# A change to a kernel

A Trainium2 kernel in raw Bass. Each change is traced through the code before it is run; then its result is given, and at the end why.

## The inputs

From the reference program:

~~~python
kernel_name = 'mk_prb_d1_jaxref_r8_6bbae1'
~~~

The reference program's inputs, by name, type and shape:

~~~text
L0_attn_x: float32 [32, 256, 128]
L0_attn_Wq: float32 [128, 128]
L0_attn_Wk: float32 [128, 128]
L0_attn_Wv: float32 [128, 128]
L0_attn_Wo: float32 [128, 128]
L0_ffn_ln1_w: float32 [128]
L0_ffn_ln1_b: float32 [128]
L0_ffn_in_proj_w: float32 [384, 128]
L0_ffn_in_proj_b: float32 [384]
L0_ffn_out_proj_w: float32 [128, 128]
L0_ffn_out_proj_b: float32 [128]
L0_ffn_ln2_w: float32 [128]
L0_ffn_ln2_b: float32 [128]
L0_ffn_router_w: float32 [8, 128]
L0_ffn_w1: float32 [8, 128, 256]
L0_ffn_w2: float32 [8, 256, 128]
~~~

## The kernel

This version passes the check below. Parts that the changes do not touch are left out, as marked.

~~~python
from contextlib import ExitStack
import concourse.bass as bass
from concourse import mybir
F32 = mybir.dt.float32
BF16 = mybir.dt.bfloat16
F16 = mybir.dt.float16
U32 = mybir.dt.uint32
I32 = mybir.dt.int32
ALU = mybir.AluOpType
ACT = mybir.ActivationFunctionType
AX = mybir.AxisListType
P = 128
NB, NS, E = 32, 256, 128
H = 16
D = E // H
EPS = 1e-5
ST = NS // P
FEAT = D + 1
ROWS = 32
# ... lines 20 to 38 left out
SEQ = 32
GPOS = TILES * QUAD
GROUPS = NS // GPOS
TOK = TILES * P
NE, FF = 8, 256
FC = FF // P
# ... lines 45 to 49 left out
SUBS = BLK // P
FULL = TOPK * NB * NS // BLK
BLOCKS = FULL + NE
CAP = NB * NS + BLK
XROWS = NE * (CAP + BLK)
ROWW = E + 1
W2_AT = 2 * FF
BIAS_AT = W2_AT + 2 * FC * E
WROW = BIAS_AT + 2 * FC
XBUFS, YBUFS = 6, 3
SPARE_AT = 8 * QUAD * FEAT + QUAD
def positive(count):
    return not isinstance(count, int) or count > 0
def present(b):
    if not isinstance(b, int):
        return (True,) * 5
    return tuple(0 <= b + d < NB for d in range(-1, 4))
def rest_steps(eng, step, first=0):
    for b in range(first, 3):
        step(b, b % 2)
    with eng.Fori(0, NB // 2 - 4) as i:
        step(2 * i + 3, 1)
        step(2 * i + 4, 0)
    for b in range(NB - 5, NB + 1):
        step(b, b % 2)
def row_head(i):
    return i ^ 1
def leading(b, p, h):
    prev, cur, nxt, prep, norm = present(b)
    if h + LEAD < H:
        return nxt, b + 1, 1 - p, h + LEAD
    return prep, b + 2, p, h + LEAD - H
def group_present(g):
    if not isinstance(g, int):
# ... lines 84 to 95 stand in the diff
class Own:
    def __init__(self):
        self.count = 0
    def next(self):
        self.count += 1
        return self.count
def attention_and_experts_kernel(nc, x, Wq, Wk, Wv, Wo, ln1_w, ln1_b, in_w_t, in_b, out_w_t, out_b,
                                 ln2_w, ln2_b, router_t, w1, w2, out):
    ctx = ExitStack()
    with ctx:
        def sb(name, shape, dt=F32):
            return ctx.enter_context(nc.sbuf_tensor(name, shape, dt))
        def sem(name):
            return ctx.enter_context(nc.semaphore(name))
        out_base = nc.dram_tensor("out_base", (NB, NS, E), F32).ap()
        token_rows = nc.dram_tensor("token_rows", (XROWS, ROWW), U32).ap()
        expert_out = nc.dram_tensor("expert_out", (XROWS, E), U32).ap()
        weight_rows = nc.dram_tensor("weight_rows", (NE * P, WROW // 2), U32).ap()
        places = nc.dram_tensor("places", (QUAD, NB, NS // QUAD * TOPK), U32).ap()
        bank = [ctx.enter_context(nc.psum_tensor(f"bank{i}", [P, 512], F32)) for i in range(8)]
        row_scores = bank[0:3]
        col_scores = bank[3:5]
        pv_bank = bank[5]
        misc = bank[6:8]
        quad_scores, seq_bank, head_bank, tail_bank = bank[0:4], bank[4:6], bank[6], bank[7]
        turn_bank, up_bank, down_bank = misc, bank[3:5], bank[0:2]
        ident = sb("ident", [P, P])
        identh = sb("identh", [P, P], F16)
        wqk = sb("wqk", [P, 2, H, D])
        wqk_raw = sb("wqk_raw", [P, 2, H, D])
        wqk_mean = sb("wqk_mean", [P, 2 * H])
        wqk_sq = sb("wqk_sq", [P, 2 * E])
        norm = sb("norm", [P, 2])
        root = sb("root", [P, 2])
# ... lines 130 to 152 left out
        stack = [sb(f"stack{p}", [P, 2, ST, H, ROWS], F16) for p in range(2)]
        flat = "p a g k -> p (a g) k"
        parts = [t[:].rearrange("p a s h k -> p (a s h) k") for t in stack]
        slots = [t[:, :, :, :, 0:SHIFT].rearrange("p a s h (m k) -> p a (s h) m k", k=FEAT) for t in stack]
# ... lines 157 to 176 left out
        w1_sb = sb("w1_sb", [P, NE, FF])
# ... lines 178 to 181 left out
        causal = sb("causal", [P, H, SEQ], BF16)
        index8 = sb("index8", [P, TILES, NE])
        below = sb("below", [P, P], BF16)
        onesb = sb("onesb", [P, P], BF16)
# ... lines 186 to 232 left out
        w1_scale = sb("w1_scale", [P, 1])
        ln2w_abs = sb("ln2w_abs", [P, 1])
        up_scale = sb("up_scale", [P, 1])
        wts = sb("wts", [P, NE, WROW], F16)
# ... lines 237 to 262 left out
        s_ident = sem("s_ident")
        s_pool = sem("s_pool")
        s_setup = sem("s_setup")
        s_vones = sem("s_vones")
        s_zeroed = sem("s_zeroed")
        s_bvw = sem("s_bvw")
        s_dve = sem("s_dve")
# ... lines 270 to 312 left out
        s_masks = sem("s_masks")
# ... lines 314 to 370 left out
        def _(pool):
# ... lines 372 to 378 left out
            pool.memset(ones[:], 1.0).then_inc(s_ident, 1)
# ... lines 380 to 384 left out
            pool.tensor_copy(identh[:], ident[:]).then_inc(s_ident, 1)
            def attention_scales():
                pool.wait_ge(s_norm, 1)
                pool.tensor_tensor(root[:], norm[:], halves[:], ALU.pow)
                pool.tensor_tensor(unroot[:], norm[:], minus_half[:, 0:2], ALU.pow).then_inc(s_root, 1)
# ... lines 390 to 399 left out
            def features_squares(n):
# ... lines 401 to 403 left out
                if isinstance(n, int) and n == 0:
                    pool.wait_ge(s_zeroed, 1)
# ... lines 406 to 422 left out
            def features_low(p):
                for a in range(2):
                    pool.tensor_copy(slots[p][:, a, :, 1 + a, :], slots[p][:, a, :, 0, :])
                for a in range(2):
                    ins = pool.tensor_tensor(slots[p][:, a, :, 2 - a, :], feat[:, a], slots[p][:, a, :, 0, :],
                                             ALU.subtract)
# ... lines 429 to 465 left out
            def group_step(g, r):
                p = r % 2
                late, tail, head, norm, ahead = group_present(g)
# ... lines 469 to 474 left out
                if isinstance(g, int) and g == GROUPS - 2:
                    scale_x(0)
                if tail:
# ... lines 478 to 480 left out
                if isinstance(g, int) and g == GROUPS - 2:
# ... lines 482 to 487 left out
                if tail:
                    add_x(g, r)
                    if isinstance(g, int) and g == GROUPS - 1:
# ... lines 491 to 525 left out
            def step(b, p):
                prev, cur, nxt, prep, norm = present(b)
                own.count = 0
                pool.sem_clear(s_pool)
                early = isinstance(b, int) and b <= 0
                second = isinstance(b, int) and b == 1
                if norm:
                    scale_x(b + 3)
                if second:
                    gather(1 - p, 1, 0)
                    gather(1 - p, 1, 1)
                if cur and not early:
                    gather_ready(b, p)
                    gather(p, 0, 0)
                if second:
                    gather(p, 0, 1)
                if prev:
                    add_selected(b - 1, 1 - p)
                if prep and not early and not second:
                    features_low(p)
                if cur and not early and not second:
                    gather(p, 0, 1)
                if norm:
                    features_squares(b + 3)
                if cur and not early:
                    gather(p, 1, 0)
                if norm:
                    features_high(1 - p)
                if early:
                    features_low(1 - p)
                if cur and early:
                    gather_ready(b, p)
                    gather(p, 0, 0)
                    gather(p, 0, 1)
                if cur and not early:
                    gather(p, 1, 1)
            def masks():
                pool.memset(onesb[:], 1.0)
# ... lines 564 to 579 left out
                pool.memset(causal[0:SEQ], 0.0).then_inc(s_pool, 1)
                pool.wait_ge(s_pool, own.next())
                pool.affine_select(out=causal[0:SEQ], in_=causal[0:SEQ], compare_op=ALU.is_ge, fill=MASKED,
# ... lines 583 to 588 left out
                ins.then_inc(s_ident, 1)
# ... lines 590 to 596 left out
            step(-1, 1)
            store_blocks()
            rest_steps(pool, step)
        @block.tensor
        def _(pe):
            def mm(o, l, r, start=True, stop=True):
                return pe.matmul(o, l, r, start=start, stop=stop, skip_group_check=True)
            def half16(m):
                return misc[m][:].bitcast(F16)
            def xn_transposes(n, p):
                pe.wait_ge(s_xn, n + 1)
                if isinstance(n, int) and n == 0:
                    pe.wait_ge(s_vexp, GROUPS)
# ... lines 610 to 614 left out
            def project_qk(n, p):
# ... lines 616 to 619 left out
                for st in range(ST):
                    ins = mm(out[:, st], xnT[p][:, st * P:(st + 1) * P], wqk[:].rearrange("p a h d -> p a (h d)"))
                ins.then_inc(s_qk_ps, 1)
            def project_v(n, p):
                for st in range(ST):
                    ins = mm(misc[1][:, st * P:(st + 1) * P], xnT[p][:, st * P:(st + 1) * P], wv[:])
                ins.then_inc(s_v_ps, 1)
            def stack_transposes(n, p, k):
                m = half16(0).rearrange("p (a g s t) -> p a g s t", a=2, g=HALF, s=ST)
                if k == 0:
                    pe.wait_ge(s_stack, n + 1)
                    if isinstance(n, int) and n == 0:
                        pe.wait_ge(s_zeroed, 1)
                for a in range(2):
                    for g in range(HALF):
                        for st in range(ST):
                            h = TILE_ROWS * (HALF * k + g)
                            ins = pe.transpose(m[:, a, g, st], stack[p][:, a, st, h:h + TILE_ROWS, :].rearrange(
                                "p h k -> p (h k)"), identh[:])
# ... lines 639 to 649 left out
            def row_pass(n, p, i, st):
                rows, q = head_rows(row_head(i))
                ins = mm(row_scores[i % 3][:, st * NS:(st + 1) * NS],
# ... lines 653 to 660 left out
            def col_pass(b, p, h, tc):
                rows, q = head_rows(h)
                ins = mm(col_scores[h % 2][:, tc * NS:(tc + 1) * NS],
# ... lines 664 to 666 left out
            def pv(b, p, g):
# ... lines 668 to 671 left out
                for tc in range(ST):
                    for j in range(4):
                        h = 4 * g + j
                        c = SLOT + BLOCK * h - SLOT * side
                        ins = mm(pv_bank[32 * j:32 * j + BLOCK, u * NS:(u + 1) * NS],
# ... lines 677 to 692 left out
            def project_out(b, p):
# ... lines 694 to 698 left out
                for st in range(ST):
                    to = misc[0][:, st * P:(st + 1) * P]
                    mm(to, oT_all[:, st * P:(st + 1) * P], wo[:], stop=False)
                    mm(to, ident[:], base_t[p][:, st], start=False, stop=False)
                    ins = mm(to, ident[:], ysel[p][:, 0, st], start=False)
                ins.then_inc(s_pr_ps, 1)
            def shift_transposes(n, k):
                pe.wait_ge(s_shift[k], n + 1)
                for st in range(ST):
                    ins = pe.transpose(half16(1)[0:SROWS, st * P:(st + 1) * P],
                                       shift[k][:, st].rearrange("p j r g -> p (j r g)"), identh[:])
                ins.then_inc(s_sht_ps[k], 1)
            def hn_transposes(n):
                pe.wait_ge(s_gxh, n + 1)
                if isinstance(n, int) and n == 0:
                    pe.wait_ge(s_group, 16 * 8)
                    pe.wait_ge(s_ident, 2)
# ... lines 716 to 720 left out
            def causal_q(n):
                pe.wait_ge(s_hn, n + 1)
                mm(head_bank[:], in_wT[:, 0:E], hnT[:]).then_inc(s_gq_ps, 1)
            def causal_k(n):
                pe.wait_ge(s_gq, n + 1)
                mm(head_bank[:], in_wT[:, E:2 * E], hnT[:]).then_inc(s_gk_ps, 1)
            def causal_v(n):
                for k in range(2):
                    pe.wait_ge(s_kexp[k], n + 1)
                for t in range(TILES):
                    ins = mm(head_bank[:, t * P:(t + 1) * P], hnT[:, t * P:(t + 1) * P], in_wT[:, 2 * E:3 * E])
                ins.then_inc(s_gv_ps, 1)
            def causal_scores(n):
                for k in range(2):
                    pe.wait_ge(s_kexp[k], n + 1)
                for r in range(QUAD):
# ... lines 737 to 739 left out
                    mm(quad_scores[r][:], seq_eye[part].rearrange("k q s -> k (q s)"),
                       causal[part].rearrange("k h t -> k (h t)"), stop=False)
                for t in range(TILES):
                    for q in range(QUAD):
                        c = t * P + q * SEQ
                        for r in range(QUAD):
                            part = slice(r * SEQ, (r + 1) * SEQ)
                            ins = mm(quad_scores[r][q * SEQ:(q + 1) * SEQ, t * P:(t + 1) * P],
# ... lines 748 to 751 left out
            def causal_pv(n):
# ... lines 753 to 758 left out
                if isinstance(n, int) and n == 1:
                    pe.wait_ge(s_setup, 2)
                for h in range(H):
                    c = (h % 8) * QUAD * FEAT
                    for t in range(TILES):
                        ins = mm(seq_bank[h // 8][t * SEQ:(t + 1) * SEQ, c:c + QUAD * FEAT],
# ... lines 765 to 768 left out
            def merged_transposes(n):
# ... lines 770 to 772 left out
                    pe.wait_ge(s_spot, n)
                else:
                    pe.wait_ge(s_setup, 1)
                for q in range(QUAD):
                    ins = pe.transpose(tail_bank[:, q * P:(q + 1) * P], so_nat[:, q].rearrange("p h d -> p (h d)"),
                                       ident[:])
                ins.then_inc(s_a_ps, 1)
            def causal_out(n):
                pe.wait_ge(s_a, n + 1)
                for t in range(TILES):
                    mm(tail_bank[:, t * P:(t + 1) * P], aT[:, t].rearrange("p n s -> p (n s)"), out_wT[:], stop=False)
                    ins = mm(tail_bank[:, t * P:(t + 1) * P], ident[:], ob_row[:], start=False)
                ins.then_inc(s_pj_ps, 1)
            def h2_transposes(n, p):
                pe.wait_ge(s_h2s, n + 1)
                for t in range(TILES):
                    ins = pe.transpose(tail_bank[:, t * P:(t + 1) * P], rows[p][:, 0, t, 0:E], ident[:])
                ins.then_inc(s_h2_ps, 1)
            def router_logits(n):
                pe.wait_ge(s_h2, n + 1)
                for t in range(TILES):
                    ins = mm(tail_bank[:, t * NE:(t + 1) * NE], hn2T[:, t * P:(t + 1) * P], router[:])
                ins.then_inc(s_lg_ps, 1)
            def ranks(n):
                pe.wait_ge(s_pick, n + 1)
                mm(tail_bank[:, 0:(COLS + 1) * NE], below[:], pick[:].rearrange("p j e -> p (j e)"), stop=False)
                for j in range(COLS):
                    ins = mm(tail_bank[:, (j + 1) * NE:(COLS + 1) * NE].rearrange("p (j e) -> p j e", e=NE), onesb[:],
                             pick[:, j:j + 1, :].broadcast_to([P, COLS - j, NE]), start=False, stop=(j == COLS - 1))
                ins.then_inc(s_rank, 1)
            def group_step(g, r):
                p = r % 2
                late, tail, head, norm, ahead = group_present(g)
                if head:
# ... lines 807 to 817 stand in the diff
                    ranks(g - 1)
                if head:
                    causal_scores(g + 1)
                if tail:
                    merged_transposes(g)
                if head:
# ... lines 824 to 839 stand in the diff
                if tail:
                    keep_warm(g, 4)
                if isinstance(g, int) and g == GROUPS - 1:
                    project_qk(1, 1)
                if tail:
                    h2_transposes(g, p)
                if isinstance(g, int) and g == GROUPS - 2:
                    project_qk(0, 0)
                if isinstance(g, int) and g == GROUPS:
                    for i in range(LEAD):
                        row_ready(0, i)
                        for st in range(ST):
                            row_pass(0, 0, i, st)
# ... lines 853 to 858 stand in the diff
                pe.wait_ge(s_masks, 1)
                mm(tail_bank[:, 2 * E:3 * E], bv_wide[:], out_wT[:])
                pe.wait_ge(s_centred, 1)
                mm(tail_bank[:, 0:2 * E], ones[:], wqk_sq[:]).then_inc(s_norm_ps, 1)
            def expert_biases():
                pe.wait_ge(s_bvw, 1)
                mm(seq_bank[0][:, SPARE_AT:SPARE_AT + 1], ones[:], w1_max[:])
                for e in range(NE):
                    for c in range(FC):
                        j = SPARE_AT + 1 + e * FC + c
                        ins = mm(seq_bank[0][:, j:j + 1], w1_sb[:, e, c * P:(c + 1) * P], ln2b[:, 0:1])
                ins.then_inc(s_bv_ps, 1)
            def turn(i):
                pe.wait_ge(s_bx[i % XBUFS], 32 * (i // XBUFS + 1))
                if i >= 2:
                    pe.wait_ge(s_turned, i - 1)
                for st in range(SUBS):
                    ins = pe.transpose(turn_bank[i % 2][:, st * P:(st + 1) * P], xrow[i % XBUFS][:, st, 0:E], ident[:])
                ins.then_inc(s_turn_ps, 1)
            def expert_up(i):
                pe.wait_ge(s_turned, i + 1)
                w, x = wrow[i % XBUFS], turned[i % 2]
                for c in range(FC):
                    if i >= 1:
                        pe.wait_ge(s_mid, FC * (i - 1) + c + 1)
                    hi, lo = slice(c * P, (c + 1) * P), slice(FF + c * P, FF + (c + 1) * P)
                    mm(up_bank[c][:], w[:, lo], x[:, 0, :], stop=False)
                    mm(up_bank[c][:], w[:, hi], x[:, 1, :], start=False, stop=False)
                    mm(up_bank[c][:], w[:, hi], x[:, 0, :], start=False).then_inc(s_up, 1)
            def expert_down(i):
                pe.wait_ge(s_mid, FC * (i + 1))
                if i >= 2:
                    pe.wait_ge(s_y, i - 1)
                w2 = wrow[i % XBUFS][:, W2_AT:BIAS_AT].bitcast(F32)
                for st in range(SUBS):
                    for c in range(FC):
                        ins = mm(down_bank[i % 2][:, st * P:(st + 1) * P], hmid[i % 2][c][:, st * P:(st + 1) * P],
                                 w2[:, c * E:(c + 1) * E], start=(c == 0), stop=(c == FC - 1))
                ins.then_inc(s_down, 1)
            def blocks():
                pe.wait_ge(s_spot, GROUPS)
                pe.wait_ge(s_zeroed, 2)
                pe.wait_ge(s_half[0], 2)
                pe.wait_ge(s_feat, 3)
                pe.wait_ge(s_sht[1], 1)
                pe.wait_ge(s_max, H + LEAD)
                turn(0)
                for i in range(BLOCKS):
                    expert_up(i)
                    if i + 1 < BLOCKS:
                        turn(i + 1)
# ... lines 910 to 915 stand in the diff
                for h in range(H):
                    if cur:
                        col_ready(b, h)
                    rows, n, q, i = leading(b, p, h)
                    if rows:
                        row_ready(n, i)
                    for half in range(ST):
                        if cur:
                            col_pass(b, p, h, half)
                        if rows:
                            row_pass(n, q, i, half)
                    if h == PE_AT["half1"] and nxt:
                        if isinstance(b, int) and b < 2:
                            pe.wait_ge(s_half[0], b + 2)
                        else:
                            pe.wait_ge(s_z, b - 1)
                        stack_transposes(b + 1, 1 - p, 1)
                    if h == PE_AT["out"] and prev:
                        if nxt:
                            pe.wait_ge(s_half[1], b + 2)
                        else:
                            pe.wait_ge(s_z, b - 1)
                        out_transposes(b - 1)
                    if h == PE_AT["merge"] and prev:
                        merge_transposes(b - 1)
                    if h == PE_AT["half0"] and prep:
                        if prev:
                            pe.wait_ge(s_oa, b)
                        elif nxt:
                            pe.wait_ge(s_half[1], b + 2)
                        stack_transposes(b + 2, p, 0)
                    if h == PE_AT["project"] and prev:
                        if prep:
# ... lines 949 to 959 left out
                    if h == PE_AT["x"] and norm:
# ... lines 961 to 965 left out
                    if h == PE_AT["qk"] and norm:
                        project_qk(b + 3, 1 - p)
                    if h == PE_AT["shift1"] and nxt:
                        if norm:
# ... lines 970 to 979 left out
            step(-1, 1)
            blocks()
            rest_steps(pe, step)
        @block.vector
        def _(dve):
            own = Own()
            def attention_setup():
# ... lines 987 to 991 left out
                dve.tensor_tensor(wqk[:].rearrange("p a h d -> p (a h) d"),
                                  wqk_raw[:].rearrange("p a h d -> p (a h) d"),
                                  wqk_mean[:].unsqueeze(2).broadcast_to([P, 2 * H, D]),
                                  ALU.subtract).then_inc(s_dve, 1)
# ... lines 996 to 998 left out
            def attention_norms():
                dve.wait_ge(s_norm_ps, 1)
                dve.tensor_tensor(ob_row[:], tail_bank[:, 2 * E:3 * E], ob_raw[:], ALU.add)
                dve.tensor_reduce(norm[:], tail_bank[:, 0:2 * E].rearrange("p (a e) -> p a e", a=2), AX.X,
                                  ALU.max).then_inc(s_setup, 1)
                dve.wait_ge(s_setup, 1)
                dve.tensor_scalar(norm[:], norm[:], float(E), 1.0e-30, ALU.mult, ALU.add).then_inc(s_norm, 1)
# ... lines 1006 to 1043 left out
            def take_max(n, i):
# ... lines 1045 to 1048 left out
                dve.tensor_reduce(rowmin[h // 8][:, :, h % TILE_ROWS, h // TILE_ROWS % HALF],
                                  row_scores[i % 3][:].rearrange("p (s t) -> p s t", s=ST),
                                  AX.X, ALU.max, negate=True).then_inc(s_max, 1)
            def split_shift(n, k):
# ... lines 1053 to 1057 left out
                dve.scalar_tensor_tensor(out=shift[k][:, :, 1].rearrange("p s r g -> p s (r g)"),
                                         in0=rowmin[k][:].rearrange("p s r g -> p s (r g)"), scalar=1.0 / UNIT,
                                         in1=shift[k][:, :, 0].rearrange("p s r g -> p s (r g)"),
                                         op0=ALU.mult, op1=ALU.subtract).then_inc(s_shift[k], 1)
# ... lines 1062 to 1086 left out
            def score_maxima(n, r):
# ... lines 1088 to 1093 left out
                dve.tensor_tensor(sdiff[:, r], ps, smax[:, r, :].unsqueeze(2).broadcast_to([P, H, SEQ]),
                                  ALU.subtract).then_inc(s_sdiff[r], 1)
# ... lines 1096 to 1101 left out
            def causal_normalise(n, k):
                dve.wait_ge(s_spv, 2 * n + k + 1)
                src = seq_bank[k][:, 0:8 * QUAD * FEAT].rearrange("p (h n c) -> p n h c", h=8, n=QUAD)
# ... lines 1105 to 1133 left out
            def choose_values(n):
# ... lines 1135 to 1143 left out
                dve.tensor_tensor(ldiff[:], top[:], top[:, :, 0:1].broadcast_to([P, TILES, NE]),
                                  ALU.subtract).then_inc(s_top, 1)
# ... lines 1146 to 1160 left out
                dve.tensor_reduce(lsum[:], lexp[:], AX.X, ALU.add)
                dve.wait_ge(s_rank, n + 1)
                dve.tensor_tensor(spot[:], tail_bank[:, 0:COLS * NE].rearrange("p (j e) -> p j e", e=NE),
                                  base[:].unsqueeze(1).broadcast_to([P, COLS, NE]), ALU.add).then_inc(s_dve, 1)
                dve.wait_ge(s_dve, own.next())
                dve.reciprocal(lsum[:], lsum[:])
                dve.tensor_tensor(base[:], base[:], tail_bank[:, COLS * NE:(COLS + 1) * NE], ALU.add)
                dve.tensor_tensor(spot[:], spot[:], pick[:, 0:COLS, :], ALU.mult).then_inc(s_dve, 1)
                dve.wait_ge(s_dve, own.next())
                dve.tensor_tensor(rows[p][:, :, :, E].rearrange("p k t -> p t k"),
                                  lexp[:, :, 0:TOPK], lsum[:].unsqueeze(2).broadcast_to([P, TILES, TOPK]), ALU.mult)
                dve.tensor_reduce(spotf[:], spot[:], AX.X, ALU.add).then_inc(s_dve, 1)
                dve.wait_ge(s_dve, own.next())
                if positive(n * 32 - 32 * p):
                    dve.wait_ge(s_placed[p], n * 8 - 8 * p)
                dve.tensor_copy(spots[p][:].rearrange("p (t k) -> p k t", k=TOPK),
                                spotf[:].rearrange("p (k t) -> p k t", k=TOPK)).then_inc(s_spot, 1)
            def group_step(g, r):
                p = r % 2
                late, tail, head, norm, ahead = group_present(g)
                own.count = 0
                dve.sem_clear(s_dve)
                if tail:
                    score_maxima(g, 1)
                    block_transposes(g, 0)
                if late:
                    make_x1(g - 1, 1 - p)
                    x1_statistics(g - 1)
                if tail:
                    score_maxima(g, 2)
                if isinstance(g, int) and GROUPS - 2 <= g < GROUPS:
                    x_statistics(g + 2 - GROUPS, g % 2)
                if norm:
# ... lines 1194 to 1203 stand in the diff
                    for r in range(1, QUAD):
                        block_transposes(g, r)
                if isinstance(g, int) and g == GROUPS:
                    block_numbers()
                    half_out(0, 0, 0)
                if late:
                    choose_values(g - 1)
                    choose_experts(g - 1)
                if tail:
                    causal_normalise(g, 0)
                if late:
# ... lines 1215 to 1220 stand in the diff
                    group_setup()
# ... lines 1222 to 1229 stand in the diff
                for r in range(1, QUAD):
                    dve.tensor_copy(causal[r * SEQ:(r + 1) * SEQ], causal[0:SEQ])
                    dve.tensor_copy(seq_eye[r * SEQ:(r + 1) * SEQ], seq_eye[0:SEQ])
                dve.memset(pick[:, COLS, :], 0.0)
                dve.tensor_copy(base[:], expert_at[:])
                dve.tensor_scalar(ln2w_top[:], ln2w[:], 1.0 / H2_TOP, None, ALU.mult)
                dve.tensor_copy(bv_wide[:], in_bT[:, 2:3].broadcast_to([P, P]))
                dve.tensor_scalar(ln2w_abs[:], ln2w[:], -1.0, None, ALU.mult)
                dve.tensor_reduce(quad_mask[:], head_mask[:].rearrange("p (r j) -> p j r", r=QUAD), AX.X,
                                  ALU.add).then_inc(s_dve, 1)
                dve.wait_ge(s_dve, own.next())
                dve.tensor_scalar(head_bias[:], quad_mask[:], in_bT[:, 1:2], None, ALU.mult)
                dve.tensor_tensor(ln2w_abs[:], ln2w_abs[:], ln2w[:], ALU.max).then_inc(s_masks, 1)
            def weight_maximum():
                dve.wait_ge(s_masks, 1)
                dve.wait_ge(s_dma_w1, 16)
                dve.tensor_reduce(w1_max[:], w1_sb[:].rearrange("p e f -> p (e f)"), AX.X, ALU.max)
                dve.tensor_reduce(w1_scale[:], w1_sb[:].rearrange("p e f -> p (e f)"), AX.X, ALU.min).then_inc(s_dve, 1)
                dve.wait_ge(s_dve, own.next())
                dve.tensor_scalar(w1_scale[:], w1_scale[:], -1.0, None, ALU.mult).then_inc(s_dve, 1)
                dve.wait_ge(s_dve, own.next())
                dve.tensor_tensor(w1_max[:], w1_max[:], w1_scale[:], ALU.max).then_inc(s_dve, 1)
                dve.wait_ge(s_dve, own.next())
                dve.tensor_scalar(w1_max[:], w1_max[:], ln2w_abs[:, 0:1], None, ALU.mult).then_inc(s_bvw, 1)
            def bias_columns():
                dve.wait_ge(s_bv_ps, 1)
                dve.tensor_copy(wts[:, :, BIAS_AT:WROW].bitcast(F32),
# ... lines 1257 to 1273 stand in the diff
                k = 1
                while k < FULL:
                    m = min(k, FULL - k)
                    dve.tensor_scalar(number[:, k:k + m], number[:, 0:m], float(k), None, ALU.add).then_inc(s_dve, 1)
                    dve.wait_ge(s_dve, own.next())
                    k += m
                dve.tensor_scalar(first_row[:], number[:], float(BLK), None, ALU.mult)
                dve.tensor_scalar(row_end[:], number[:], float(BLK), float(BLK), ALU.mult, ALU.add).then_inc(s_dve, 1)
                dve.wait_ge(s_dve, own.next())
            def block_table():
                own.count = 0
                dve.sem_clear(s_dve)
                dve.tensor_tensor(count[:], base[0:1, :], expert_at[0:1, :], ALU.subtract).then_inc(s_dve, 1)
                dve.wait_ge(s_dve, own.next())
                most = NB * NS // BLK
                dve.tensor_tensor(started[:], count[:].unsqueeze(2).broadcast_to([1, NE, most]),
                                  row_end[:, 0:most].unsqueeze(1).broadcast_to([1, NE, most]), ALU.is_ge)
                dve.tensor_scalar(tail_row[:], count[:], -float(BLK), 0.0, ALU.add, ALU.max).then_inc(s_dve, 1)
                dve.wait_ge(s_dve, own.next())
                dve.tensor_reduce(filled[:], started[:], AX.X, ALU.add)
                dve.tensor_tensor(tail_row[:], tail_row[:], expert_at[0:1, :], ALU.add).then_inc(s_dve, 1)
                dve.wait_ge(s_dve, own.next())
                dve.tensor_scalar(jump[:], filled[:], -float(BLK), float(CAP), ALU.mult, ALU.add)
                dve.tensor_copy(tail_at[:], tail_row[:])
                last = filled
                for k in range(3):
                    d = 1 << k
                    dve.tensor_copy(ends[k][:, 0:d], last[:, 0:d])
                    dve.tensor_tensor(ends[k][:, d:NE], last[:, d:NE], last[:, 0:NE - d], ALU.add).then_inc(s_dve, 1)
                    dve.wait_ge(s_dve, own.next())
                    last = ends[k]
                dve.tensor_tensor(past[:], number[:].unsqueeze(2).broadcast_to([1, FULL, NE]),
                                  last[:].unsqueeze(1).broadcast_to([1, FULL, NE]), ALU.is_ge).then_inc(s_dve, 1)
# ... lines 1307 to 1318 left out
            def turn_out(i):
# ... lines 1320 to 1324 left out
                dve.tensor_tensor(turned[i % 2][:, 1, :], turn_bank[i % 2][:], turned[i % 2][:, 0, :],
                                  ALU.subtract).then_inc(s_turned, 1)
# ... lines 1327 to 1343 left out
            def step(b, p):
                prev, cur, nxt, prep, norm = present(b)
                own.count = 0
                dve.sem_clear(s_dve)
                for h in range(H):
                    if h == DVE_AT["half1"] and nxt:
                        half_out(b + 1, 1 - p, 1)
                    if h == DVE_AT["out"] and prev:
                        normalise_out(b - 1)
                    if h == DVE_AT["half0"] and prep:
                        half_out(b + 2, p, 0)
                    if h == DVE_AT["statistics"] and norm:
                        x_statistics(b + 3, 1 - p)
                    if h == DVE_AT["shift1"] and nxt:
                        split_shift(b + 1, 1)
                    rows, n, q, i = leading(b, p, h)
                    if rows:
                        take_max(n, i)
                    if h == DVE_AT["shift0"] and nxt:
                        split_shift(b + 1, 0)
            def zero():
# ... lines 1365 to 1367 left out
                for t in stack:
# ... lines 1369 to 1377 left out
                for t in stack:
                    ins = dve.memset(t[:, 1, :, :, SHIFT:SHIFT + SPARTS], UNIT)
                ins.then_inc(s_zeroed, 1)
                dve.wait_ge(s_zeroed, 1)
# ... lines 1382 to 1386 left out
            dve.memset(pv_bank[:], 0.0).then_inc(s_zeroed, 1)
            step(-1, 1)
            blocks()
            rest_steps(dve, step)
        @block.scalar
        def _(act):
# ... lines 1393 to 1427 left out
            def v_out(n, p):
                act.wait_ge(s_v_ps, n + 1)
                if isinstance(n, int) and n == 0:
                    act.wait_ge(s_zeroed, 1)
# ... lines 1432 to 1460 left out
            def expand_k(n, k):
                act.wait_ge(s_gk_ps, n + 1)
                if isinstance(n, int) and n == 0:
                    act.wait_ge(s_masks, 1)
# ... lines 1465 to 1532 left out
            def group_step(g, r):
                p = r % 2
                late, tail, head, norm, ahead = group_present(g)
                if late:
                    second_rows(g - 1, 1 - p)
                if isinstance(g, int) and g == GROUPS - 1:
                    normalise_x(1, 1)
                if norm:
                    centred_rows(g + 2, (r + 2) % 4)
                if tail:
# ... lines 1543 to 1546 left out
                if norm:
# ... lines 1548 to 1551 left out
                if isinstance(g, int) and g == GROUPS - 2:
                    normalise_x(0, 0)
                if isinstance(g, int) and g == GROUPS - 1:
                    x_out(1, 1)
                if tail:
                    normalise_x1(g, p)
                if isinstance(g, int) and g == GROUPS - 2:
                    x_out(0, 0)
                if isinstance(g, int) and g == GROUPS - 1:
                    features(1)
                if norm:
# ... lines 1563 to 1565 left out
                if tail:
# ... lines 1567 to 1569 left out
                if isinstance(g, int) and g == GROUPS - 2:
                    features(0)
                if norm:
                    expand_k(g + 2, 0)
                    expand_k(g + 2, 1)
                if tail:
# ... lines 1576 to 1587 left out
            def step(b, p):
                prev, cur, nxt, prep, norm = present(b)
                for h in range(H):
                    if cur:
                        probabilities(b, h)
                    if h == ACT_AT["normalise"] and norm:
                        normalise_x(b + 3, 1 - p)
                    if h == ACT_AT["copy_out"] and prev:
                        copy_out(b - 1)
                    if h == ACT_AT["features"] and norm:
                        features(b + 3)
                    if h == ACT_AT["shift1"] and cur and not (isinstance(b, int) and b == 0):
                        shift_out(b, 1)
                    if h == ACT_AT["v"] and nxt:
                        v_out(b + 1, 1 - p)
                    if h == ACT_AT["merged"] and prev:
                        merged_out(b - 1)
                    if h == ACT_AT["output"] and prev:
                        take_output(b - 1, 1 - p)
                    if h == ACT_AT["shift0"] and nxt:
                        shift_out(b + 1, 0)
                    if h == ACT_AT["x"] and norm:
                        x_out(b + 3, 1 - p)
# ... lines 1611 to 1613 left out
            step(-1, 1)
            shift_out(0, 1)
            blocks()
            rest_steps(act, step)
        @block.sync
        def _(sp):
# ... lines 1620 to 1633 left out
                        sp.dma_start(place[p][:, st], places[:, b].rearrange("q (s m k) -> s m q k", s=ST, k=TOPK)[st]
                                     ).then_inc(s_placein[p], 16)
            def load_base(b, p):
                if positive(b - 1):
                    sp.wait_ge(s_pr_ps, b - 1)
                sp.dma_start(base_t[p][:], out_base[b].rearrange("(s p) e -> p s e", p=P)).then_inc(s_based[p], 16)
            def store_out(b, p):
                sp.wait_ge(s_z, b + 1)
                sp.dma_start(out[b].rearrange("(s p) e -> p s e", p=P), z_out[p][:]).then_inc(s_out[p], 16)
            def token(a, n, q):
                return a.rearrange("b (g t q) e -> g q b t e", t=TILES, q=QUAD)[n, q]
            def load_x_group(n, r):
                if positive(n - 3):
                    sp.wait_ge(s_acc, n - 3)
                for q in range(QUAD):
                    sp.dma_start(xg[r][q * SEQ:(q + 1) * SEQ], token(x, n, q)).then_inc(s_xg[r], 16)
            def store_base(n, p):
                sp.wait_ge(s_acc, n + 1)
                for q in range(QUAD):
                    sp.dma_start(token(out_base, n, q), acc[p][q * SEQ:(q + 1) * SEQ]).then_inc(s_accd[p], 16)
            def store_places(n, p):
                sp.wait_ge(s_spot, n + 1)
                with nc.allow_non_contiguous_dma(reason="a token's places, by position"):
                    sp.dma_start(places.rearrange("q b (g c) -> g (q b) c", c=COLS)[n], spots[p][:]).then_inc(s_placed[p], 16)
            def group_step(g, r):
                p = r % 2
                late, tail, head, norm, ahead = group_present(g)
                if ahead:
                    load_x_group(g + 3, (r + 3) % 4)
                if isinstance(g, int) and g == -3:
                    load_group_weights()
                if isinstance(g, int) and g == -2:
                    load_weights()
                if isinstance(g, int) and g == -1:
# ... lines 1668 to 1674 stand in the diff
                    store_places(g - 1, 1 - p)
                if tail:
                    store_base(g, p)
            def load_group_weights():
                with nc.allow_non_contiguous_dma(reason="the biases, once"):
                    for dst, src in ((in_wT[:], in_w_t), (in_bT[:], in_b.rearrange("(c p) -> p c", p=P)),
                                     (ln1w[:], ln1_w.rearrange("(p a) -> p a", a=1)),
                                     (ln1b[:], ln1_b.rearrange("(p a) -> p a", a=1)),
                                     (ln2w[:], ln2_w.rearrange("(p a) -> p a", a=1)),
                                     (ln2b[:], ln2_b.rearrange("(p a) -> p a", a=1)),
                                     (router[:], router_t), (out_wT[:], out_w_t)):
                        sp.dma_start(dst, src).then_inc(s_group, 16)
            def load_weights():
                with nc.allow_non_contiguous_dma(reason="weights, once"):
                    sp.dma_start(w1_sb[:], w1.rearrange("e h f -> h e f")).then_inc(s_dma_w1, 16)
                    for dst, src in ((wqk_raw[:, 0], Wq.rearrange("e (h d) -> e h d", h=H)),
                                     (wqk_raw[:, 1], Wk.rearrange("e (h d) -> e h d", h=H)),
                                     (ob_raw[:], out_b.rearrange("(a e) -> a e", a=1).broadcast_to([P, E]))):
                        sp.dma_start(dst, src).then_inc(s_dma_w, 16)
                    sp.dma_start(wv[:], Wv).then_inc(s_dma_w, 16)
                    for c in range(FC):
                        at = W2_AT + 2 * c * E
                        sp.dma_start(wts[:, :, at:at + 2 * E].bitcast(F32),
                                     w2.rearrange("e (c f) h -> c f e h", c=FC)[c]).then_inc(s_dma_w2, 16)
                for h in range(H):
                    u, side, j = h // 8, h // 4 % 2, h % 4
                    row = (8 * u + 2 * j + side) * D
                    sp.dma_start(wo[row:row + D, :], Wo[h * D:(h + 1) * D, :]).then_inc(s_dma_wo, 16)
                load_x(0, 0)
                load_x(1, 1)
            def clear_first():
                sp.wait_ge(s_blank, 1)
                for e in range(NE):
# ... lines 1708 to 1728 left out
            def blocks():
# ... lines 1730 to 1732 left out
                for p in range(2):
                    sp.wait_ge(s_scat[p], 16 * COLS * GROUPS // 2)
                for i in range(BLOCKS):
                    load_block(i)
            def step(b, p):
                prev, cur, nxt, prep, norm = present(b)
                if cur:
                    place_shift(b, p, 1)
                if nxt:
                    load_place(b + 1, 1 - p)
                if cur:
                    load_base(b, p)
                if norm and not (isinstance(b, int) and b + 4 >= NB):
                    load_x(b + 4, p)
                if nxt:
                    place_shift(b + 1, 1 - p, 0)
                if prev:
                    store_out(b - 1, 1 - p)
# ... lines 1751 to 1753 left out
            for p in range(2):
                sp.wait_ge(s_accd[p], 64 * GROUPS // 2)
                sp.wait_ge(s_placed[p], 16 * GROUPS // 2)
            rest_steps(sp, step, -1)
# ... lines 1758 to 1779 left out
~~~

## The check

Each version is built for the chip and then run in the instruction-level simulator with its race detector on. The run must end, and the outputs must be finite and agree with the reference within bounds. A version can fail by a data race, a semaphore race, a deadlock, NaN or inf, wrong values, a read of memory that it has not written, or a refusal by the build. The simulator fills memory that was never written with NaN and refuses most reads of bytes that still belong to an earlier tile.

## Change 1, to the kernel above

~~~diff
--- before.py
+++ after.py
@@ -84,12 +84,7 @@
         return (True,) * 5
     return tuple(0 <= g + d < GROUPS for d in range(-1, 4))
 def run_groups(eng, step):
-    for g in range(-3, 3):
-        step(g, g % 4)
-    with eng.Fori(0, 2) as i:
-        for j in range(4):
-            step(4 * i + j + 3, (j + 3) % 4)
-    for g in range(11, GROUPS + 1):
+    for g in range(-3, GROUPS + 1):
         step(g, g % 4)
 def landed(n, r):
     return n * 16 + (64 - 16 * r)
@@ -807,11 +802,14 @@
                     causal_k(g + 1)
                 if isinstance(g, int) and g == -1:
                     weight_sums()
+                    keep_warm(g, 5)
                 if isinstance(g, int) and g == GROUPS:
                     pe.wait_ge(s_feat, 2)
                     stack_transposes(0, 0, 0)
                 if late:
                     router_logits(g - 1)
+                if isinstance(g, int) and g == 0:
+                    expert_biases()
                 if tail:
                     causal_pv(g)
                 if late:
@@ -824,16 +822,18 @@
                     causal_v(g + 1)
                 if tail:
                     causal_out(g)
-                    if isinstance(g, int) and g == 0:
-                        expert_biases()
                     keep_warm(g, 4)
                 if isinstance(g, int) and g == GROUPS - 2:
                     xn_transposes(0, 0)
                 if isinstance(g, int) and g == GROUPS - 1:
                     xn_transposes(1, 1)
+                if isinstance(g, int) and g == -2:
+                    keep_warm(g, 14)
+                if isinstance(g, int) and g == -1:
+                    keep_warm(g, 8)
                 if norm:
                     hn_transposes(g + 2)
-                if tail:
+                if tail or isinstance(g, int) and g < 0 and norm:
                     keep_warm(g, 4)
                 if norm:
                     causal_q(g + 2)
@@ -853,6 +853,8 @@
             def keep_warm(g, times):
                 if isinstance(g, int) and g == 0:
                     return
+                if isinstance(g, int) and g == -2:
+                    pe.wait_ge(s_ident, 3)
                 for i in range(times):
                     mm(seq_bank[0][:], onesb[:], causal[:].rearrange("k h t -> k (h t)"))
             def weight_sums():
@@ -910,6 +912,8 @@
                     if i >= 1:
                         expert_down(i - 1)
                 expert_down(BLOCKS - 1)
+                for i in range(4):
+                    mm(row_scores[2][:], onesb[:], causal[:].rearrange("k h t -> k (h t)"))
                 pe.wait_ge(s_y, BLOCKS)
             def step(b, p):
                 prev, cur, nxt, prep, norm = present(b)
@@ -1194,10 +1198,10 @@
                     group_statistics(g + 2, (r + 2) % 4)
                 if isinstance(g, int) and g == -1:
                     attention_norms()
+                    weight_maximum()
                 if tail:
                     score_maxima(g, 3)
                     if isinstance(g, int) and g == 0:
-                        weight_maximum()
                         attention_scales()
                     if isinstance(g, int) and g == 1:
                         bias_columns()
@@ -1215,6 +1219,10 @@
                     make_spots(g - 1, 1 - p)
                 if tail:
                     causal_normalise(g, 1)
+                if isinstance(g, int) and g == 1:
+                    expert_scales()
+                if isinstance(g, int) and 2 <= g < 2 + NE:
+                    expert_weights(g - 2)
                 if head:
                     score_maxima(g + 1, 0)
                 if isinstance(g, int) and g == -2:
@@ -1222,8 +1230,6 @@
                     attention_setup()
                 if isinstance(g, int) and g == -1:
                     attention_gains()
-                if isinstance(g, int) and g == 1:
-                    expert_weights()
             def group_setup():
                 dve.wait_ge(s_group, 16 * 8)
                 dve.wait_ge(s_ident, 3)
@@ -1257,17 +1263,18 @@
                                 seq_bank[0][:, SPARE_AT + 1:SPARE_AT + 1 + NE * FC].rearrange("p (e c) -> p e c", e=NE))
                 dve.tensor_scalar(w1_sum[:], seq_bank[0][:, SPARE_AT:SPARE_AT + 1], 1.0e-30, None,
                                   ALU.add).then_inc(s_setup, 1)
-            def expert_weights():
+            def expert_scales():
                 dve.wait_ge(s_setup, 2)
                 dve.tensor_scalar(up_scale[:], w1_sum[:], 1.0 / (H2_TOP * W1_TOP), None, ALU.mult)
                 dve.reciprocal(w1_scale[:], w1_sum[:]).then_inc(s_dve, 1)
                 dve.wait_ge(s_dve, own.next())
                 dve.tensor_scalar(w1_scale[:], w1_scale[:], ln2w[:, 0:1], W1_TOP, ALU.mult, ALU.mult).then_inc(s_dve, 1)
                 dve.wait_ge(s_dve, own.next())
-                dve.tensor_scalar(wts[:, :, 0:FF], w1_sb[:], w1_scale[:, 0:1], None, ALU.mult).then_inc(s_dve, 1)
-                dve.wait_ge(s_dve, own.next())
-                dve.scalar_tensor_tensor(out=wts[:, :, FF:2 * FF], in0=w1_sb[:], scalar=w1_scale[:, 0:1],
-                                         in1=wts[:, :, 0:FF], op0=ALU.mult, op1=ALU.subtract).then_inc(s_setup, 1)
+            def expert_weights(e):
+                dve.tensor_scalar(wts[:, e, 0:FF], w1_sb[:, e], w1_scale[:, 0:1], None, ALU.mult).then_inc(s_dve, 1)
+                dve.wait_ge(s_dve, own.next())
+                dve.scalar_tensor_tensor(out=wts[:, e, FF:2 * FF], in0=w1_sb[:, e], scalar=w1_scale[:, 0:1],
+                                         in1=wts[:, e, 0:FF], op0=ALU.mult, op1=ALU.subtract).then_inc(s_setup, 1)
             def block_numbers():
                 dve.memset(number[:, 0:1], 0.0).then_inc(s_dve, 1)
                 dve.wait_ge(s_dve, own.next())
@@ -1668,7 +1675,8 @@
                     clear_first()
                 if isinstance(g, int) and g == 2:
                     clear_ends()
-                    sp.wait_ge(s_setup, 3)
+                if isinstance(g, int) and g == 3 + NE:
+                    sp.wait_ge(s_setup, 2 + NE)
                     sp.wait_ge(s_dma_w2, 16 * FC)
                     sp.dma_start(weight_rows.rearrange("(e p) c -> p e c", p=P), wts[:].bitcast(U32)).then_inc(s_wput, 16)
                 if late:
~~~

### Trace

1. The hunks, in order.
- `run_groups`: the `Fori` is gone, and `g` runs -3..GROUPS as ints with `r = g % 4`.
- PE `group_step`: `keep_warm(g, 5)` after `weight_sums` at g=-1. `expert_biases` moves ahead of `causal_pv` at g=0 (`seq_bank[0]`, `s_bvw`, `s_bv_ps`). `keep_warm(g, 14)` at g=-2, `keep_warm(g, 8)` at g=-1, and `keep_warm(g, 4)` after `hn_transposes` at g=-2 and -1.
- `keep_warm`: a wait on `s_ident` 3 at g=-2. It reads `onesb` and `causal` and writes `seq_bank[0]`.
- PE `blocks`: four matmuls into `row_scores[2]` (bank 2).
- DVE: `weight_maximum` moves to g=-1. `expert_scales` runs at g=1 and `expert_weights(e)` at g=2..9, each of these incrementing `s_setup`.
- SP: the `weight_rows` store moves from g=2 to g=3+NE=11 and waits for `s_setup` 2+NE=10.

2. Unrolling. The old loop gave 4*i+j+3 for i in 0..1 and j in 0..3, which is g=3..10 with r=(j+3)%4. The new `g % 4` gives g=3→3, g=4→0, g=10→2, the same values. `isinstance(g, int)` is now true everywhere, and the new tests at g=2..9 need that. Presence flags are computed by range instead of all True; for g=3..10 they stay all True provided GROUPS >= 14. The old tail began at 11, which fits that. Nothing breaks here.

3. `s_setup` count. `attention_norms` adds 1 (g=-1), `bias_columns` adds 1 (g=1, total 2), and `expert_weights(0..7)` add 8 (g=2..9, total 10). SP waits for 2+8=10 at g=11. DVE does not need anything from SP's g=11 to reach g=9 on the printed lines. `merged_transposes` waits for 1 at n=0 and `causal_pv` waits for 2 at n=1, both with unchanged meaning. The count agrees.

4. `expert_scales` to `expert_weights`. `w1_scale` gets its last write with `.then_inc(s_dve, 1)`, followed by `dve.wait_ge(s_dve, own.next())`, so the multiplication is complete before g=2. Inside `expert_weights(e)`, the high half is written with an increment and awaited before the low half reads it. At the next step `own.count = 0` and `sem_clear(s_dve)` follow a completed wait, since the last instruction increments `s_setup`. Slices `wts[:, e, 0:FF]` and `w1_sb[:, e]` are both [P, 256]. Legal and ordered.

5. `weight_maximum` at g=-1. It waits for `s_masks` 1, set in `group_setup` at DVE g=-2, and `s_dma_w1` 16, loaded by SP at g=-2. `ln2w_abs` is written by the instruction that increments `s_masks`. Could DVE now stall PE in a circle? Before it, `attention_norms` waits for `s_norm_ps`, which PE increments in `weight_sums` at its g=-1. That needs `s_masks` and `s_centred`, both due from earlier setup (the `s_centred` increment is not printed). No cycle appears in the printed waits.

6. `expert_biases` before `causal_pv(0)`. It writes `seq_bank[0]` columns SPARE_AT=8*4*9+4=292 up to 308. `causal_pv` writes columns 0..287. A later `start=True` in that bank clears written bits but not data, as the Trainium skill's PSUM page says, so the sums survive. Could `keep_warm` overwrite them before `bias_columns` reads? At g=0 `keep_warm` returns at once. At g=1 `causal_pv(1)` first does `pe.wait_ge(s_setup, 2)`, which `bias_columns` sets on its last read of the bank. The next `keep_warm(1, 4)` comes later on PE. Closed by that wait.

7. `row_scores[2]` in `blocks`. Bank 2 is used by neither `up_bank` (3, 4), `down_bank` (0, 1) nor `turn_bank` (6, 7). Earlier row scores in it are consumed: PE waits for `s_max` H+LEAD at the head of `blocks`, which covers `take_max` of all passes issued by then. `causal[:]` and `onesb[:]` are long written. This one holds.

8. `keep_warm(g, 14)` at g=-2. In this step only `norm` (and `ahead`) is true: g+2=0 is in range, g+1=-1 is not. PE at g=-3 has `norm` false, so on the printed lines nothing precedes the fourteen matmuls except `pe.wait_ge(s_ident, 3)`. They read `causal[:]`, all 128 partitions. Who writes them? Pool writes `causal[0:SEQ]`, partitions 0..31, by memset and `affine_select`, before the third `s_ident` increment.

9. The other 96 partitions are written in `group_setup` on DVE: `for r in range(1, QUAD): dve.tensor_copy(causal[r * SEQ:(r + 1) * SEQ], causal[0:SEQ])`. That code itself begins with `dve.wait_ge(s_group, 16 * 8)` and `dve.wait_ge(s_ident, 3)`. So the same `s_ident` value that releases PE also releases DVE's writes. Completion of those copies is published by `s_masks`, and PE does not wait for that before g=-1's `weight_sums`.

10. Is there an indirect edge? `hn_transposes(0)`, with waits on `s_gxh` and `s_group`, comes after the fourteen matmuls. In the reverse direction, `group_setup` has no wait on a PE semaphore. Neither the PE read before the write nor the write before the read is forced. The architecture page of the Trainium skill says engines are independent and only semaphores order them. The accesses to `causal[32:128]` are a read on PE and writes on DVE with no order.

11. Which symptom comes first? PE is free as soon as `s_ident` is 3. DVE has its g=-2 statistics and the eight weight loads ahead of the copies, so the first matmuls probably read those partitions before they have been written, as NaN. The results go to `seq_bank[0]`, a scratch use overwritten later. So an unwritten read is a rival report. If a hidden line did initialise the whole tile, the race against DVE's copies would still stand.

12. The extra `keep_warm(g, 4)` at g=-2 lies after `hn_transposes(0)` and still has no `s_masks` wait, so it has the same defect. At g=-1 the five, eight and four repeats follow `weight_sums`, which waits for `s_masks` 1, and are ordered.

13. Weighing. The semaphore totals, the moved DVE work and the bank reuse all hold. The warm-up matmuls at g=-2 read `causal[32:128]` with no ordering against DVE's copies, on every schedule. The forecast is a data race, with the read of unwritten memory as the nearest alternative and NaN on the way behind it.

Verdict before the run: it fails with a data race (chance of passing: 5 in 100).

### Result

The version read memory that it had not written, or went out of bounds.

~~~text
RuntimeError: Attempt to read data for sbuf tensor causal (id: 75) accessed memory that's partially uninitialized
~~~

## Trying a fix

Steps 8 to 12 found this fault: the message's `causal` is the tile that `keep_warm(g, 14)` reads whole at g=-2, with partitions 32 to 127 uncopied. The wait must be for `s_masks` 1, incremented after DVE's copies; in `keep_warm` it covers both g=-2 calls.

~~~diff
--- before.py
+++ after.py
@@ -855,5 +855,5 @@
                     return
                 if isinstance(g, int) and g == -2:
-                    pe.wait_ge(s_ident, 3)
+                    pe.wait_ge(s_masks, 1)
                 for i in range(times):
                     mm(seq_bank[0][:], onesb[:], causal[:].rearrange("k h t -> k (h t)"))
~~~

`s_masks` 1 comes after the copies into `causal`, and DVE has by then waited for `s_ident` 3, which covers `onesb`. The new risk is a circle: PE now waits before `hn_transposes(0)`, so nothing that DVE needs before `group_setup` ends may come from PE. The printed lines show no such need. A fault further on, in the moved biases or the split expert weights, could still have been hidden, but their counts agree. Chance of passing: 88 in 100.

The patched version passed the check.

The run confirms that `pe.wait_ge(s_masks, 1)` cures the fault: no `causal` read precedes DVE's copies. The patched version was not run on a chip. The patch gives up the overlap of the fourteen matmuls with the eight loads that `s_group` counts and with `group_setup`, and `hn_transposes(0)` now also comes after the `s_masks` increment. That nothing ahead of `group_setup` on DVE waits for a later PE instruction rests partly on lines left out; the run ended, so no such circle exists there. Reading only `onesb[0:SEQ]` and `causal[0:SEQ]` at `g == -2` under `s_ident` 3 would be another place to mend, untried.

## Why change 1 failed

A value of a semaphore publishes only what was written before its increment: `s_ident` 3 covers the first 32 partitions of the tile and `s_masks` covers the rest. The rule comes from the printed increments and the message. Before the change `keep_warm` ran only under `tail` and returned at `g == 0`, so its first matmuls came at `g == 1`, after the wait in `weight_sums`.

On a chip the output would probably be unharmed (not run): the warm-up reads leave `causal` unchanged, and the product lands in `seq_bank[0]` as scratch that later matmuls overwrite.

The trace in hindsight. Steps 8 to 10 reached the real cause. The ranking in step 13 failed. It put the race first as present "on every schedule", although step 11 had already worked out that DVE's copies sit behind the statistics and `dve.wait_ge(s_group, 16 * 8)`, while PE waits only for `s_ident`. When PE's first read is likely to come before any DVE write to those partitions, an unwritten read is met first. Step 11 expected the bytes to be read as NaN; the message shows the read itself being refused.

Step 12 holds on the printed lines: the extra `keep_warm(g, 4)` at -2 is a second unordered read, though the run stopped at the first of the two calls. The other counts hold: `s_setup` reaches 10 by `g` 9, and spare columns 292 to 308 lie beyond 0 to 287.

To carry over. When a read is added or moved earlier, list every writer of each partition range it reads and the semaphore that publishes each write. If nothing wrote the bytes before, the read is one that the simulator refuses (as it refused this matmul's read of `causal`), and the reader's waits are likely to be met well before the first writer's own waits, forecast an unwritten read ahead of a race.
